# A change to a kernel

A Trainium2 kernel in raw Bass. Each change is traced through the code before it is run; then its result is given, and at the end why.

## The inputs

From the reference program:

~~~python
kernel_name = 'mk_gnn_preln_d4_gnn_r8_96d3c5'
~~~

The reference program's inputs, by name, type and shape:

~~~text
x: float32 [12500, 64]
src: int32 [200000]
dst: int32 [200000]
edge_attr_3: float32 [200000, 3]
L0_gnn_W: float32 [8, 64, 64]
L0_gnn_root: float32 [64, 64]
L0_gnn_gamma: float32 [64]
L0_gnn_beta: float32 [64]
L1_gnn_W_l: float32 [64, 64]
L1_gnn_W_r: float32 [64, 64]
L1_gnn_att: float32 [64]
L1_gnn_bias: float32 [64]
L2_gnn_W0: float32 [64, 64]
L2_gnn_b0: float32 [64]
L2_gnn_W1: float32 [64, 64]
L2_gnn_b1: float32 [64]
L2_gnn_W2: float32 [64, 64]
L2_gnn_b2: float32 [64]
L3_gnn_W: float32 [64, 128]
L3_gnn_b: float32 [64]
~~~

## The kernel

This version passes the check below. Parts that the changes do not touch are left out, as marked.

~~~python
import concourse.bass as bass
from concourse import mybir
from contextlib import ExitStack
def gnn_stack_kernel(
    nc, x, src, dst, edge_attr, W0, root, gamma, beta, W_l, W_r, att, bias1,
    gW0, gb0, gW1, gb1, gW2, gb2, W3, b3, out,
):
    fp32 = mybir.dt.float32
    bf16 = mybir.dt.bfloat16
    fp32r = mybir.dt.float32r
    i32 = mybir.dt.int32
    ALU = mybir.AluOpType
    ACT = mybir.ActivationFunctionType
    AX = mybir.AxisListType.X
    P = 128
    N, F = x.shape
    E = src.shape[0]
    D = edge_attr.shape[1]
    KS = W0.shape[0]
    T = (N + P - 1) // P
    TF = N // P
    NR = N - TF * P
    J = 4
    S = 8
    SD = 4
    GE = J * P
    NG = -(-E // (GE * S)) * S
    IT = NG // S
    NB = -(-NG * J // P)
    CH = NB * P
    EB = E // (P * P)
    ER = (E - EB * P * P) // P
    EL = E - EB * P * P - ER * P
    BG = 28
    BC = BG * J
    NBLK = NG // BG
    TG = 7
    NT = T // TG
    TS = 2 * TG
    NS = T // TS
    assert NBLK * BG == NG and NBLK % 2 == 0 and 2 * BG % S == 0 and BG > 2 * S
    assert TS * NS == T and NT % 2 == 0 and KS == 2 ** D and D == 3 and 2 * F == P
    BIG = 1.0e30
    EPS = 1e-5
    SLOPE = 0.2
    spline_tab = nc.dram_tensor("spline_tab", (T * P, F), fp32).ap()
    gat_tab = nc.dram_tensor("gat_tab", (T * P, 2 * F), fp32).ap()
    sum_tab = nc.dram_tensor("sum_tab", (T * P, 3 * F), bf16).ap()
    dst_rows = nc.dram_tensor("dst_rows", (CH * P,), fp32).ap()
    bounds_dram = nc.dram_tensor("bounds_dram", (NB * P // J * 2,), i32).ap()
    ctx = ExitStack()
    with ctx:
        def sb(name, shape, dt=fp32):
            return ctx.enter_context(nc.sbuf_tensor(name, shape, dt))
        def pb(name, cols):
            return ctx.enter_context(nc.psum_tensor(name, [P, cols], fp32))
        def sem(name):
            return ctx.enter_context(nc.semaphore(name))
        X = sb("X", [P, T * F])
        H = sb("H", [P, T * F])
        A = sb("A", [P, T * F])
        R = sb("R", [P, T * F])
        Q = sb("Q", [P, T * 3 * F], bf16)
        Xv, Hv, Av, Rv = (a[:, :].rearrange("p (t f) -> p t f", f=F) for a in (X, H, A, R))
# ... lines 65 to 72 left out
        gath_sum = gath[:, :].bitcast(bf16).rearrange("p (s j c) -> p s j c", s=S, j=J)[:, :, :, 0:3 * F]
        ident = sb("ident", [P, P])
        ones = sb("ones", [P, P])
        iota_row = sb("iota_row", [P, P])
# ... lines 77 to 108 left out
        wmin = H[:, NB * P:2 * NB * P].rearrange("p (b e) -> p b e", b=NB)
        hat = Q[:, 0:NG * J * D * 4].bitcast(fp32).rearrange("p (c d w) -> p c d w", d=D, w=2)
        z = R[:, 0:2 * J * KS * F].rearrange("p (w j c) -> p w j c", w=2, j=J)
        o = 2 * J * KS * F
        zt = R[:, o:o + GE]
        o += GE
        hat2 = R[:, o:o + 4 * J].rearrange("p (j a b) -> p j a b", a=2, b=2)
        hat8 = R[:, o + 4 * J:o + 12 * J].rearrange("p (j a b) -> p j a b", a=2, b=4)
        Q32 = Q[:, :].bitcast(fp32)
        dst_bc = Q32[:, 0:SD * GE].rearrange("p (s e) -> p s e", s=SD)
        o = SD * GE
        neg = Q32[:, o:o + GE]
        sT = Q32[:, o + GE:o + 3 * GE]
        o += 3 * GE
        em, pr, prT = (Q32[:, o + k * GE:o + (k + 1) * GE] for k in range(3))
        floor = sb("floor", [P, 1])
        neg_max = sb("neg_max", [P, 1])
        diff = sb("diff", [P, 1])
        gmax = sb("gmax", [P, 1])
        edge_count = sb("edge_count", [P, 4])
        decay = sb("decay", [P, 4])
        row_sum = sb("row_sum", [P, 4])
        ones_r = sb("ones_r", [P, 2], fp32r)
        one_hot = sb("one_hot", [P, 4 * GE], fp32r)
        oh32r = one_hot[:, 0:GE].rearrange("p (j n) -> p j n", j=J)
        oh32 = one_hot[:, 0:GE].bitcast(fp32).rearrange("p (j n) -> p j n", j=J)
        oT = one_hot[:, :]
        oT32 = one_hot[:, :].bitcast(fp32)
        xr_hi = sb("xr_hi", [P, 2 * F], fp32r)
        xr_lo = sb("xr_lo", [P, 2 * F], fp32r)
        oh16 = sb("oh16", [P, GE], bf16)
        oh16v = oh16[:, :].rearrange("p (j n) -> p j n", j=J)
        psA = pb("psA", 1024)
        psB = pb("psB", 1024)
        psCD = pb("psCD", 1024)
        psC, psD = psCD[:, 0:512], psCD[:, 512:1024]
        psE = pb("psE", 1024)
        ps_turned, ps_product = (psA, psB), (psCD, psE)
        loaded_edges = sem("loaded_edges")
        loaded_nodes = sem("loaded_nodes")
        loaded_params = sem("loaded_params")
        raw_clear = sem("raw_clear")
        pool_const = sem("pool_const")
        pool_step = sem("pool_step")
        rows_float = sem("rows_float")
        rows_stored = sem("rows_stored")
        set_t = sem("set_t")
        set_e = sem("set_e")
        bounds_ready = sem("bounds_ready")
        bounds_stored = sem("bounds_stored")
        bounds_loaded = sem("bounds_loaded")
        link_sem = sem("link_sem")
        node_act = sem("node_act")
        node_vec = sem("node_vec")
        layer_in = sem("layer_in")
        layer_sem = sem("layer_sem")
        rows_ready = sem("rows_ready")
        high_ready = sem("high_ready")
        rest_ready = sem("rest_ready")
        middle_ready = sem("middle_ready")
        piece_split = sem("piece_split")
        oh16_ready = sem("oh16_ready")
        sum16_ready = sem("sum16_ready")
        bn_ask = sem("bn_ask")
        bn_sum = sem("bn_sum")
        table_rows = sem("table_rows")
        table_ready = sem("table_ready")
        staged = sem("staged")
        prod_t = sem("prod_t")
        prod_te = sem("prod_te")
        prod_m = sem("prod_m")
        prod_me = sem("prod_me")
        w_ready = sem("w_ready")
        list_ready = sem("list_ready")
        block_copied = sem("block_copied")
        gathered = [sem(f"gathered{s}") for s in range(S)]
        slot_free = [sem(f"slot_free{s}") for s in range(S)]
        bc_ready = [sem(f"bc_ready{s}") for s in range(SD)]
        bc_free = [sem(f"bc_free{s}") for s in range(SD)]
        hat2_ready = sem("hat2_ready")
        hat8_ready = sem("hat8_ready")
        z_ready = sem("z_ready")
        oh_ready = [sem(f"oh_ready{j}") for j in range(J)]
        oh_used = [sem(f"oh_used{j}") for j in range(J)]
        zt_ready = sem("zt_ready")
        spline_sum = sem("spline_sum")
        spline_added = sem("spline_added")
        mask_ready = sem("mask_ready")
        xr_ready = sem("xr_ready")
        s_ready = sem("s_ready")
        sT_ready = sem("sT_ready")
        e_ready = sem("e_ready")
        neg_ready = sem("neg_ready")
        gmax_ready = sem("gmax_ready")
# ... lines 203 to 215 left out
        SPLINE, GAT, GCN, SAGE = 0, 1, 2, 5
        G_ROOT, G_GAT, G_GCN, G_SAGE = 0, NT, 2 * NT, 5 * NT
        def vec(k, cols=F):
            return vecs[:, k * F:k * F + cols]
        def over_tiles(ap):
            return ap.unsqueeze(1).to_broadcast([P, T, F])
        def over_features(ap):
            return ap.unsqueeze(2).to_broadcast([P, T, F])
        def wait_apart(eng, register, semaphore, target):
            eng.reg_mov(register, target)
            eng.wait_ge(loaded_edges, 16 * 9)
            eng.wait_ge(semaphore, register)
        def group_bounds(eng, i, regs):
            eng.load(regs, bounds[0:1, bass.ds(i * 2 * S, 2 * S)])
        def tiles(eng, regs, s):
            lo = eng.snap(regs[2 * s], min_val=0, max_val=T - 1)
            hi = eng.snap(regs[2 * s + 1], min_val=1, max_val=T)
            return eng.Fori(lo, hi)
        def registers(eng, name, n):
            regs = [eng.alloc_register(f"{name}{k}") for k in range(n)]
            for r in regs:
                eng.reg_mov(r, 0)
            return regs
        def shift(eng, regs, value):
            for k in range(len(regs) - 1, 0, -1):
                eng.reg_mov(regs[k], regs[k - 1])
            eng.reg_mov(regs[0], value)
        def ring(v, back, slots, stride, width=None):
            return bass.ds(((v + (slots - back) % slots) & (slots - 1)) * stride, width or stride)
        def this_visit(eng, visit):
            return eng.snap(visit, min_val=1, max_val=NG * T + LAG)
        LAG = 4
        def piece(a, c):
            return a[:, c * TS:(c + 1) * TS, :]
        @block.sync
        def _(sp):
            sp.wait_ge(raw_clear, 1)
            for raw, lst in ((raw_dst, dst), (raw_src, src)):
                full = EB * P * P
                sp.dma_start(raw[:, 0:EB, :], lst[0:full].rearrange("(b r e) -> r b e", b=EB, r=P)).then_inc(loaded_edges, 16)
                sp.dma_start(raw[0:ER, EB, :], lst[full:full + ER * P].rearrange("(r e) -> r e", e=P)).then_inc(loaded_edges, 16)
                sp.dma_start(raw[ER:ER + 1, EB, 0:EL], lst[full + ER * P:E].rearrange("(r e) -> r e", r=1)).then_inc(loaded_edges, 16)
            ea = edge_attr.rearrange("e d -> (e d)")
            full = EB * P * P * D
            sp.dma_start(raw_att[:, 0:EB, :], ea[0:full].rearrange("(b r e) -> r b e", b=EB, r=P)).then_inc(loaded_edges, 16)
            sp.dma_start(raw_att[0:ER, EB, :], ea[full:full + ER * P * D].rearrange("(r e) -> r e", r=ER)).then_inc(loaded_edges, 16)
            sp.dma_start(raw_att[ER:ER + 1, EB, 0:EL * D], ea[full + ER * P * D:E * D].rearrange("(r e) -> r e", r=1)).then_inc(loaded_edges, 16)
            sp.dma_start(Xv[:, 0:TF, :], x[0:TF * P, :].rearrange("(t p) f -> p t f", p=P)).then_inc(loaded_nodes, 16)
            sp.dma_start(Xv[0:NR, TF, :], x[TF * P:N, :]).then_inc(loaded_nodes, 16)
            sp.wait_ge(rows_float, 1)
            sp.dma_start(dst_rows.rearrange("(b r e) -> r b e", b=NB, r=P), rawf_dst).then_inc(rows_stored, 16)
            sp.wait_ge(bounds_ready, 1)
            sp.dma_start(bounds_dram.rearrange("(b g) -> b g", b=NB), bnd_i[:, :]).then_inc(bounds_stored, 16)
            sp.wait_ge(bounds_stored, 16)
            sp.dma_start(bounds[:, :], bounds_dram.rearrange("(a g) -> a g", a=1)).then_inc(bounds_loaded, 16)
            def dst_pass():
                with sp.Fori(0, IT) as i:
                    for s in range(S):
                        sp.wait_ge(bc_free[s % SD], i * (S // SD) + (s // SD + 1))
                        row = dst_rows[bass.ds(i * (S * GE) + s * GE, GE)]
                        sp.dma_start(dst_bc[:, s % SD, :],
                                     row.rearrange("(a e) -> a e", a=1).to_broadcast([P, GE])).then_inc(bc_ready[s % SD], 16)
            sp.wait_ge(table_rows, 1)
            sp.dma_start(spline_tab.rearrange("(t p) f -> p t f", p=P), Hv).then_inc(table_ready, 16)
            sp.wait_ge(table_rows, 2)
            rows = gat_tab.rearrange("(t p) (a f) -> p t a f", p=P, a=2)
            for a in range(2):
                sp.dma_start(rows[:, :, a, :], Av).then_inc(table_ready, 16)
            sp.wait_ge(rows_stored, 16)
            dst_pass()
            split_rows = sum_tab.rearrange("(t p) c -> p t c", p=P)
            Qrows = Q[:, :].rearrange("p (t c) -> p t c", t=T)
            def store_pieces(before):
                for c in range(NS):
                    sp.wait_ge(piece_split, before + (c + 1))
                    piece = slice(c * TS, (c + 1) * TS)
                    sp.dma_start(split_rows[:, piece, :], Qrows[:, piece, :]).then_inc(table_ready, 16)
            with sp.Fori(0, 3) as layer:
                store_pieces(layer * NS)
            store_pieces(3 * NS)
            sp.wait_ge(out_ready, 1)
            sp.dma_start(out[0:TF * P, :].rearrange("(t p) f -> p t f", p=P), Xv[:, 0:TF, :]).then_inc(stored, 16)
            sp.dma_start(out[TF * P:N, :], Xv[0:NR, TF, :]).then_inc(stored, 16)
            sp.wait_ge(stored, 32)
        @block.gpsimd
        def _(pool):
            nc.gpsimd.memset(ident[:, :], 0.0).then_inc(pool_step, 1)
            nc.gpsimd.memset(ones[:, :], 1.0).then_inc(pool_step, 1)
            nc.gpsimd.iota(iota_row[:, :], [[1, P]], base=0, channel_multiplier=0,
                           allow_small_or_imprecise_dtypes=True).then_inc(pool_step, 1)
            nc.gpsimd.iota(tile_base[:, :], [[P, T]], base=0, channel_multiplier=0,
                           allow_small_or_imprecise_dtypes=True).then_inc(pool_step, 1)
            nc.gpsimd.iota(node_no[:, :], [[P, T]], base=0, channel_multiplier=1,
                           allow_small_or_imprecise_dtypes=True).then_inc(pool_step, 1)
            pool.wait_ge(pool_step, 5)
            nc.gpsimd.affine_select(out=ident[:, :], in_=ident[:, :], compare_op=ALU.not_equal, fill=1.0,
                                    base=0, pattern=[[-1, P]], channel_multiplier=1).then_inc(pool_const, 1)
            pool_count = pool.alloc_register("pool_count")
            def copy_block(half, block):
                nc.gpsimd.tensor_copy(idx_block[:, half * BC:(half + 1) * BC], srci[:, bass.ds(block * BC, BC)]).then_inc(block_copied, 1)
            def edge_pass(table, dest, before, done, early, tables_stored):
                wait_apart(pool, pool_count, table_ready, tables_stored)
                with pool.Fori(0, NBLK // 2) as i:
                    for h in range(2):
                        wait_apart(pool, pool_count, block_copied, i * 2 + (before + h + 1))
                        for k in range(BG):
                            s = (h * BG + k) % S
                            if k == S:
                                copy_block(1 - h, i * 2 + (h + 1))
                            wait_apart(pool, pool_count, slot_free[s],
                                       i * (2 * BG // S) + (done + (h * BG + k) // S + 1 + (early if s >= LAG else 0)))
                            for j in range(J):
                                c = h * BC + k * J + j
                                nc.gpsimd.indirect_dma_start(
                                    out=dest[:, s, j, :], out_offset=None, in_=table,
                                    in_offset=bass.IndirectOffsetOnAxis(ap=idx_block[:, c:c + 1], axis=0),
                                ).then_inc(gathered[s], 16)
            pool.wait_ge(list_ready, 1)
            copy_block(0, 0)
            edge_pass(spline_tab, gath_spline, SPLINE * NBLK, SPLINE * IT, 1, 16)
            edge_pass(gat_tab, gath_gat, GAT * NBLK, GAT * IT, 2, 48)
            with pool.Fori(0, 3) as layer:
                edge_pass(sum_tab, gath_sum, layer * NBLK + GCN * NBLK, layer * IT + GCN * IT, 2, layer * (16 * NS) + (48 + 16 * NS))
            edge_pass(sum_tab, gath_sum, SAGE * NBLK, SAGE * IT, 2, 48 + 4 * 16 * NS)
        @block.scalar
        def _(act):
            def bc(v, n=F):
                return v.rearrange("(a f) -> a f", a=1).to_broadcast([P, n])
            for k, v in ((GAM, gamma), (BET, beta), (ATT, att), (B1, bias1), (GB, gb0), (GB + 1, gb1), (GB + 2, gb2), (B3, b3)):
                act.dma_start(vec(k), bc(v)).then_inc(loaded_params, 16)
            act.dma_start(w_spline[:, :].rearrange("p (k o) -> p k o", o=F),
                          W0.rearrange("(k s) c o -> (s c) k o", s=2)).then_inc(loaded_params, 16)
            act.dma_start(w_root[:, :], root).then_inc(loaded_params, 16)
            act.dma_start(w_gat[:, 0:F], W_l).then_inc(loaded_params, 16)
            act.dma_start(w_gat[:, F:2 * F], W_r).then_inc(loaded_params, 16)
            for k, w in enumerate((gW0, gW1, gW2)):
                act.dma_start(w_gcn[:, k * F:(k + 1) * F], w).then_inc(loaded_params, 16)
            act.dma_start(w3_raw[:, :], W3).then_inc(loaded_params, 16)
            for a in range(2):
                act.dma_start(att_col[a * F:(a + 1) * F, :], att.rearrange("(f a) -> f a", a=1)).then_inc(loaded_params, 16)
            steps = [0]
            def node_step(src_ap, dst_ap, func):
                steps[0] += 1
                act.wait_ge(node_vec, steps[0])
                nc.scalar.activation(dst_ap, src_ap, func).then_inc(node_act, 1)
            def layernorm_steps():
                node_step(R[:, :], H[:, :], ACT.Square)
                node_step(s2[:, :], s2[:, :], ACT.Sqrt)
            def split_steps(rows, rest, before, pieces):
                act.wait_ge(rows_ready, before + 1)
                for c in range(NS + 1):
                    if c < NS:
                        nc.scalar.activation(piece(Qv[:, :, 0, :], c), piece(rows, c), ACT.Copy).then_inc(high_ready, 1)
                    if c > 0:
                        act.wait_ge(rest_ready, pieces + c)
                        nc.scalar.activation(piece(Qv[:, :, 1, :], c - 1), piece(rest, c - 1), ACT.Copy).then_inc(middle_ready, 1)
            def stage_tiles(parts, first, func=ACT.Copy):
                K = sum(p.shape[2] for p in parts)
                with act.Fori(0, NT // 2) as i:
                    for w in range(2):
                        to = stage[:, w * TG * P:w * TG * P + TG * K].rearrange("p (t k) -> p t k", k=K)
                        act.wait_ge(prod_t, i * 2 + (first + w + 1))
                        at = 0
                        for part in parts:
                            k = part.shape[2]
                            nc.scalar.activation(to[:, :, at:at + k], part[:, bass.ds(i * (2 * TG) + w * TG, TG), :],
                                                 func).then_inc(staged, 1)
                            at += k
            regs = [act.alloc_register(f"act_bound{k}") for k in range(2 * S)]
            visit = act.alloc_register("act_visit")
            act.reg_mov(visit, 0)
            layernorm_steps()
            act.wait_ge(bounds_loaded, 16)
            def spline_visit():
                act.reg_add(visit, visit, 1)
                v = this_visit(act, visit)
                act.wait_ge(spline_sum, visit)
                nc.scalar.activation(edge_count[:, ring(v, 1, 4, 1)], psE[:, ring(v, 1, 2, GE, 1)], ACT.Copy)
                nc.scalar.activation(zt, psA[:, ring(v, 1, 2, GE)], ACT.Copy).then_inc(zt_ready, 1)
            with act.Fori(0, IT) as i:
                group_bounds(act, i, regs)
# ... lines 397 to 411 left out
            def gat_visit(t):
# ... lines 413 to 416 left out
                for part, rows in ((xr_hi, Hv), (xr_lo, Rv)):
                    nc.scalar.activation(part[:, :].rearrange("p (a f) -> p a f", a=2),
                                         rows[:, bass.ds(t, 1), :].to_broadcast([P, 2, F]), ACT.Copy).then_inc(xr_ready, 1)
                act.wait_ge(pT_ready, visit)
                nc.scalar.activation(prT, psC[:, 0:GE], ACT.Copy).then_inc(pT_moved, 1)
                act.wait_ge(diff_ready, visit)
                c = ring(v, 2, 4, 1)
                nc.scalar.activation(decay[:, c], diff[:, :], ACT.Exp)
                nc.scalar.activation(pr, em, ACT.Exp, bias=neg_max[:, :], accum_out=row_sum[:, c]).then_inc(p_ready, 1)
                nc.scalar.activation(neg, oT32[:, ring(v, 1, 4, GE)], ACT.Copy, bias=-BIG, scale=BIG).then_inc(neg_ready, 1)
            with act.Fori(0, IT) as i:
                group_bounds(act, i, regs)
# ... lines 429 to 434 left out
            with act.Fori(0, 3) as layer:
                act.wait_ge(layer_in, layer + 2)
                stage_tiles([Hv], layer * NT + G_GCN, ACT.Relu)
                split_steps(Rv, Hv, layer, layer * NS)
# ... lines 439 to 443 left out
        def _(pe):
# ... lines 445 to 449 left out
            for n, (rows, k) in enumerate(jobs):
                if n >= 2:
                    pe.wait_ge(set_e, n - 1)
                nc.tensor.transpose(psA[:, (n % 2) * 512:(n % 2) * 512 + P], rows, ident[:, :]).then_inc(set_t, 1)
            nc.tensor.transpose(psB[0:NB, 0:P], cmm[:, 0:NB], ident[:, :]).then_inc(set_t, 1)
            nc.tensor.transpose(psB[0:NB, 512:512 + P], cmm[:, NB:2 * NB], ident[:, :]).then_inc(set_t, 1)
            pe.wait_ge(loaded_params, 16 * 18)
            nc.tensor.transpose(psC[:, 0:F], w3_raw[:, :], ident[0:F, 0:F]).then_inc(set_t, 1)
            pe_count = pe.alloc_register("pe_count")
            def product(K, weights, NW, first, parts=1, staged_before=None):
                with pe.Fori(0, NT // 2) as i:
                    for w in range(2):
                        wait_apart(pe, pe_count, staged, i * (2 * parts) + (staged_before + (w + 1) * parts))
                        for k in range(TG):
                            at = w * TG * P + k * K
                            ins = nc.tensor.transpose(ps_turned[w][0:K, k * P:(k + 1) * P], stage[:, at:at + K], ident[:, :])
                        ins.then_inc(prod_t, 1)
                    for w in range(2):
                        pe.wait_ge(prod_te, i * 2 + (first + w + 1))
                        for k in range(TG):
                            at = w * TG * P + k * P
                            ins = nc.tensor.matmul(ps_product[w][:, k * NW:(k + 1) * NW], hT[0:K, at:at + P], weights,
                                                   start=True, stop=True)
                        ins.then_inc(prod_m, 1)
            regs = [pe.alloc_register(f"pe_bound{k}") for k in range(2 * S)]
            visit = pe.alloc_register("pe_visit")
            pe.reg_mov(visit, 0)
            pe.wait_ge(bounds_loaded, 16)
            def spline_visit(w):
# ... lines 479 to 492 left out
                for k in range(KS // 2):
                    ins = nc.tensor.matmul(psCD[:, ring(v, 1, 2, GE, F)], zt[:, k * P:(k + 1) * P], w_spline[:, k * F:(k + 1) * F],
                                           start=(k == 0), stop=(k == KS // 2 - 1))
                ins.then_inc(spline_sum, 1)
            pe.wait_ge(visits_init, 1)
            with pe.Fori(0, IT) as i:
# ... lines 499 to 506 left out
            for n in range(2):
                pe.wait_ge(bn_ask, n + 1)
                nc.tensor.matmul(psC[:, 0:F], ones[:, :], bn[:, n * F:(n + 1) * F], start=True, stop=True).then_inc(bn_sum, 1)
            product(F, w_gat[:, :], 2 * F, G_GAT, staged_before=NT)
            pe.reg_mov(visit, 0)
# ... lines 512 to 515 left out
            def gat_visit(s):
                pe.reg_add(visit, visit, 1)
                pe.reg_add(next_visit, visit, 1)
                pe.reg_add(twice, twice, 2)
                shift(pe, slots, s * J * P)
                v = this_visit(pe, visit)
                pair = ring(v, 0, 2, GE)
                pe.wait_ge(p_ready, visit)
                for j in range(J):
                    ins = nc.tensor.transpose(psC[:, j * P:(j + 1) * P], pr[:, j * P:(j + 1) * P], ident[:, :])
                ins.then_inc(pT_ready, 1)
                pe.wait_ge(xr_ready, twice)
                pe.wait_ge(sT_ready, visit)
                onehot = oT[:, ring(v, 0, 4, GE)]
                nc.tensor.matmul(psA[:, pair], xr_hi[:, :], onehot, start=True, stop=False)
                nc.tensor.matmul(psA[:, pair], xr_lo[:, :], onehot, start=False, stop=False)
                for j in range(J):
                    ins = nc.tensor.matmul(psA[:, bass.ds((v & 1) * GE + j * P, P)], gath_gat[:, s, j, :], ident[:, :],
                                           start=False, stop=(j == J - 1))
                ins.then_inc(s_ready, 1)
                pe.wait_ge(sT_ready, next_visit)
                pe.wait_ge(gmax_ready, visit)
                nc.tensor.matmul(psB[:, 0:GE], att_mat[:, :], sT[:, ring(v, 1, 2, GE)],
                                 start=True, stop=True).then_inc(e_ready, 1)
                pe.wait_ge(pT_moved, visit)
                pe.wait_ge(att_added, visit)
                for j in range(J):
                    o = pe.snap(slots[3], min_val=0, max_val=(S - 1) * J * P)
                    ins = nc.tensor.matmul(psD[:, 0:F], prT[:, j * P:(j + 1) * P], gath[:, bass.ds(o + j * P, F)],
                                           start=(j == 0), stop=(j == J - 1))
                ins.then_inc(att_sum, 1)
            pe.wait_ge(visits_init, 2)
            with pe.Fori(0, IT) as i:
                group_bounds(pe, i, regs)
                for s in range(S):
                    pe.wait_ge(gathered[s], (i + (GAT * IT + 1)) * (16 * J))
                    with tiles(pe, regs, s):
                        gat_visit(s)
            with pe.Fori(0, LAG):
                gat_visit(0)
            pe.reg_mov(visit, 0)
            def sum_pass(done):
                with pe.Fori(0, IT) as i:
                    group_bounds(pe, i, regs)
                    for s in range(S):
                        pe.wait_ge(gathered[s], (i + done + 1) * (16 * J))
                        with tiles(pe, regs, s):
                            pe.reg_add(visit, visit, 1)
                            pe.wait_ge(oh16_ready, visit)
                            for j in range(J):
                                for part in range(3):
                                    ins = nc.tensor.matmul(psD[:, 0:F], oh16v[:, j, :], gath_sum[:, s, j, part * F:(part + 1) * F],
                                                           start=(j == 0 and part == 0), stop=(j == J - 1 and part == 2))
                            ins.then_inc(sum16_ready, 1)
            with pe.Fori(0, 3) as layer:
                wait_apart(pe, pe_count, w_ready, layer + 1)
                product(F, w_cur[:, :], F, layer * NT + G_GCN, staged_before=layer * NT + 2 * NT)
                sum_pass(layer * IT + GCN * IT)
            sum_pass(SAGE * IT)
            product(2 * F, w3[:, :], F, G_SAGE, parts=2, staged_before=5 * NT)
        @block.vector
        def _(dve):
            chain = [0]
            def link(ins):
                chain[0] += 1
                ins.then_inc(link_sem, 1)
                dve.wait_ge(link_sem, chain[0])
            V = nc.vector
            V.memset(raw_dst[:, EB, :], -1)
            V.memset(raw_src[:, EB, :], 0)
            V.memset(Xv[:, TF, :], 0.0)
            V.memset(raw_att[:, EB, :], 0.0).then_inc(raw_clear, 1)
            dve.wait_ge(loaded_edges, 16 * 9)
            V.tensor_copy(rawf_src, raw_src)
            link(V.tensor_copy(rawf_dst, raw_dst))
            link(V.tensor_scalar(wmin, rawf_dst, 0.0, 2.0 * N, ALU.is_lt, ALU.mult))
            link(V.tensor_tensor(wmin, wmin, rawf_dst, ALU.add))
            V.tensor_reduce(cmm[:, 0:NB], wmin, AX, ALU.min)
            V.tensor_reduce(cmm[:, NB:2 * NB], rawf_dst, AX, ALU.max).then_inc(rows_float, 1)
            for n in range((2 + D) * NB):
                b = n % NB
                ps = psA[:, (n % 2) * 512:(n % 2) * 512 + P]
                at = slice(b * P, (b + 1) * P)
                dve.wait_ge(set_t, n + 1)
# ... lines 600 to 606 left out
            dve.wait_ge(set_e, (2 + D) * NB)
            V.tensor_copy(srci[:, NBLK * BC:(NBLK + 1) * BC], srci[:, 0:BC]).then_inc(list_ready, 1)
            link(V.tensor_scalar(hat[:, :, :, 0], hat[:, :, :, 1], -1.0, 1.0, ALU.mult, ALU.add))
            dve.wait_ge(set_t, (2 + D) * NB + 2)
            bf = bnd_f[:, :].rearrange("b (g w) -> b g w", w=2)
            bi = bnd_i[:, :].rearrange("b (g w) -> b g w", w=2)
            V.tensor_reduce(bf[:, :, 0], psB[0:NB, 0:P].rearrange("b (g j) -> b g j", j=J), AX, ALU.min)
            link(V.tensor_reduce(bf[:, :, 1], psB[0:NB, 512:512 + P].rearrange("b (g j) -> b g j", j=J), AX, ALU.max))
            link(V.tensor_scalar(bf[:, :, 0], bf[:, :, 0], float(T * P - 1), None, ALU.min))
            link(V.tensor_tensor(bf[:, :, 1], bf[:, :, 1], bf[:, :, 0], ALU.max))
# ... lines 617 to 626 left out
            link(V.memset(cnt[:, :], 0.0))
            for semaphore in slot_free + bc_free + [prod_t, prod_t]:
                V.engine_nop().then_inc(semaphore, 1)
            asked = [0]
            def ask_act(ins):
                asked[0] += 1
                ins.then_inc(node_vec, 1)
                dve.wait_ge(node_act, asked[0])
            def layernorm_relu():
                link(V.tensor_reduce(s1[:, :], Xv, AX, ALU.add))
                link(V.tensor_scalar(s1[:, :], s1[:, :], 1.0 / F, None, ALU.mult))
                ask_act(V.tensor_tensor(Rv, Xv, over_features(s1[:, :]), ALU.subtract))
                link(V.tensor_reduce(s2[:, :], Hv, AX, ALU.add))
                ask_act(V.tensor_scalar(s2[:, :], s2[:, :], 1.0 / F, EPS, ALU.mult, ALU.add))
                link(V.reciprocal(s2[:, :], s2[:, :]))
                return V.scalar_tensor_tensor(Hv, Rv, 0.0, over_features(s2[:, :]), ALU.max, ALU.mult)
            regs = [dve.alloc_register(f"dve_bound{k}") for k in range(2 * S)]
            visit = dve.alloc_register("dve_visit")
            dve.reg_mov(visit, 0)
            def free_slot(s):
                V.engine_nop().then_inc(slot_free[s], 1)
            dve.wait_ge(loaded_nodes, 32)
            layernorm_relu().then_inc(table_rows, 1)
# ... lines 650 to 654 left out
            for a in (psA, psCD, psE):
                V.memset(a[:, :], 0.0)
            for semaphore in oh_used + [spline_sum, spline_added]:
                V.engine_nop().then_inc(semaphore, 1)
            V.engine_nop().then_inc(visits_init, 1)
            then = registers(dve, "dve_tile", 5)
            def spline_visit(t, chunk_col):
                dve.reg_add(visit, visit, 1)
                shift(dve, then, t)
                for j in range(J):
                    dve.wait_ge(oh_used[j], visit)
                    if chunk_col is None:
                        V.tensor_scalar(oh32r[:, j, :], iota_row[:, :], 0.0, None, ALU.mult).then_inc(oh_ready[j], 1)
                    else:
                        V.tensor_scalar(oh32r[:, j, :], iota_row[:, :], tile_base[:, bass.ds(t, 1)],
                                        dstf[:, bass.ds(chunk_col + j, 1)], ALU.add, ALU.is_equal).then_inc(oh_ready[j], 1)
                dve.wait_ge(spline_sum, visit)
                dve.wait_ge(spline_added, visit)
# ... lines 673 to 675 left out
                V.tensor_tensor(o_t, o_t, psCD[:, ring(v, 2, 2, GE, F)].unsqueeze(1), ALU.add)
                V.tensor_tensor(c_t, c_t, edge_count[:, ring(v, 2, 4, 1)], ALU.add).then_inc(spline_added, 1)
            def give_back(s):
                free_slot((s - LAG) % S)
            with dve.Fori(0, IT) as i:
                group_bounds(dve, i, regs)
                for s in range(S):
                    col = i * (S * J) + s * J
                    h3 = hat[:, bass.ds(col, J), :, :]
                    V.tensor_tensor(hat2, h3[:, :, 1, :].unsqueeze(3).to_broadcast([P, J, 2, 2]),
                                    h3[:, :, 0, :].unsqueeze(2).to_broadcast([P, J, 2, 2]), ALU.mult).then_inc(hat2_ready, 1)
                    dve.wait_ge(hat2_ready, i * S + (s + 1))
                    V.tensor_tensor(hat8, h3[:, :, 2, :].unsqueeze(3).to_broadcast([P, J, 2, 4]),
# ... lines 689 to 703 left out
            def product_steps(first, K, evac):
                with dve.Fori(0, NT // 2) as i:
                    for w in range(2):
                        dve.wait_ge(prod_t, i * 2 + (first + w + 3))
                        V.tensor_copy(hT[0:K, w * TG * P:(w + 1) * TG * P], ps_turned[w][0:K, 0:TG * P]).then_inc(prod_te, 1)
                    for w in range(2):
                        dve.wait_ge(prod_m, i * 2 + (first + w + 1))
                        evac(bass.ds(i * (2 * TG) + w * TG, TG), ps_product[w])
# ... lines 712 to 718 left out
            def root_out(tiles, ps):
                at = Av[:, tiles, :]
                V.tensor_tensor(at, at, ps[:, 0:TG * F].rearrange("p (t f) -> p t f", f=F), ALU.add)
            product_steps(G_ROOT, F, root_out)
            link(V.engine_nop())
            V.tensor_reduce(bn[:, 0:F], Av.rearrange("p t f -> p f t"), AX, ALU.add).then_inc(bn_ask, 1)
            dve.wait_ge(bn_sum, 1)
            link(V.tensor_scalar(bn[:, 2 * F:3 * F], psC[:, 0:F], 1.0 / N, None, ALU.mult))
            link(V.tensor_tensor(Av, Av, over_tiles(bn[:, 2 * F:3 * F]), ALU.subtract))
            V.tensor_scalar(Av[:, T - 1, :], Av[:, T - 1, :], pad_mask[:, 0:1], None, ALU.mult)
            ask_act(V.engine_nop())
            V.tensor_reduce(bn[:, F:2 * F], Hv.rearrange("p t f -> p f t"), AX, ALU.add).then_inc(bn_ask, 1)
            dve.wait_ge(bn_sum, 2)
            ask_act(V.tensor_scalar(bn[:, 3 * F:4 * F], psC[:, 0:F], 1.0 / N, EPS, ALU.mult, ALU.add))
# ... lines 733 to 741 left out
            def gat_out(tiles, ps):
                ps = ps[:, 0:TG * 2 * F].rearrange("p (t a f) -> p t a f", a=2, f=F)
                V.tensor_copy(Av[:, tiles, :], ps[:, :, 0, :])
                V.tensor_copy(Rv[:, tiles, :], ps[:, :, 1, :])
            product_steps(G_GAT, F, gat_out)
            V.engine_nop().then_inc(table_rows, 1)
            link(V.engine_nop())
            link(V.tensor_tensor(H[:, :], A[:, :], R[:, :], ALU.add))
# ... lines 750 to 763 left out
            V.tensor_scalar(oT.rearrange("p (a n) -> p a n", n=P), iota_row[:, :].unsqueeze(1).to_broadcast([P, 4 * J, P]),
                            0.0, None, ALU.mult)
            for semaphore in (s_ready, sT_ready, e_ready, p_ready, neg_ready, att_sum):
                V.engine_nop().then_inc(semaphore, 1)
            V.engine_nop().then_inc(visits_init, 1)
            link(V.engine_nop())
            dve.reg_mov(visit, 0)
            for r in then:
                dve.reg_mov(r, 0)
            def gat_visit(t, row):
                dve.reg_add(visit, visit, 1)
                shift(dve, then, t)
                v = this_visit(dve, visit)
                onehot, old = ring(v, 0, 4, GE), ring(v, 1, 2, GE)
                if row is None:
                    V.tensor_scalar(oT[:, onehot], dst_bc[:, 0, :], -2.0, None, ALU.is_equal).then_inc(mask_ready, 1)
                else:
                    V.tensor_scalar(oT[:, onehot], row, node_no[:, bass.ds(t, 1)], None, ALU.is_equal).then_inc(mask_ready, 1)
                dve.wait_ge(loaded_edges, 16 * 9)
                dve.wait_ge(neg_ready, visit)
                dve.wait_ge(e_ready, visit)
                V.tensor_tensor_reduce(out=em, in0=psB[:, 0:GE], in1=neg, scale=1.0,
                                       scalar=-3.0e38, op0=ALU.add, op1=ALU.max, accum_out=gmax[:, :]).then_inc(gmax_ready, 1)
                dve.wait_ge(s_ready, visit)
                V.tensor_scalar(sT[:, old], psA[:, old], floor[:, 0:1], None, ALU.max).then_inc(sT_ready, 1)
                dve.wait_ge(gmax_ready, visit)
                m_t = mx[:, bass.ds(dve.snap(then[2], min_val=0, max_val=T - 1), 1)]
                V.tensor_scalar(neg_max[:, :], gmax[:, :], m_t, -1.0, ALU.max, ALU.mult).then_inc(new_max, 1)
                dve.wait_ge(att_sum, visit)
                u = dve.snap(then[4], min_val=0, max_val=T - 1)
                c = ring(v, 4, 4, 1)
                l_t, o_t = den[:, bass.ds(u, 1)], Av[:, bass.ds(u, 1), :]
                V.scalar_tensor_tensor(l_t, l_t, decay[:, c], row_sum[:, c], ALU.mult, ALU.add)
                dve.wait_ge(new_max, visit)
                V.tensor_tensor(diff[:, :], m_t, neg_max[:, :], ALU.add).then_inc(diff_ready, 1)
                V.scalar_tensor_tensor(o_t, o_t, decay[:, c], psD[:, 0:F].unsqueeze(1), ALU.mult, ALU.add).then_inc(att_added, 1)
                dve.wait_ge(diff_ready, visit)
                V.tensor_scalar(m_t, neg_max[:, :], -1.0, None, ALU.mult).then_inc(max_kept, 1)
            with dve.Fori(0, IT) as i:
                group_bounds(dve, i, regs)
                for s in range(S):
                    dve.wait_ge(bc_ready[s % SD], (i * (S // SD) + (s // SD + 1)) * 16)
                    with tiles(dve, regs, s) as t:
                        gat_visit(t, dst_bc[:, s % SD, :])
                    V.engine_nop().then_inc(bc_free[s % SD], 1)
                    give_back(s)
            with dve.Fori(0, LAG) as t:
                gat_visit(t, None)
            for s in range(LAG):
                give_back(s)
            dve.reg_add(visit, visit, 1)
            dve.wait_ge(loaded_edges, 16 * 9)
            dve.wait_ge(neg_ready, visit)
            link(V.engine_nop())
            link(V.reciprocal(s1[:, :], den[:, :]))
            link(V.tensor_tensor(Av, Av, over_features(s1[:, :]), ALU.mult))
            link(V.tensor_tensor(X[:, :], X[:, :], A[:, :], ALU.add))
            layernorm_relu().then_inc(layer_in, 1)
            dve.reg_mov(visit, 0)
            def sum_pass():
                with dve.Fori(0, IT) as i:
                    group_bounds(dve, i, regs)
                    for s in range(S):
                        col = i * (S * J) + s * J
                        with tiles(dve, regs, s) as t:
                            dve.reg_add(visit, visit, 1)
                            V.scalar_tensor_tensor(oh16v, iota_row[:, :].unsqueeze(1).to_broadcast([P, J, P]),
                                                   tile_base[:, bass.ds(t, 1)],
                                                   dstf[:, bass.ds(col, J)].unsqueeze(2).to_broadcast([P, J, P]),
                                                   ALU.add, ALU.is_equal).then_inc(oh16_ready, 1)
                            dve.wait_ge(sum16_ready, visit)
                            V.tensor_tensor(Av[:, bass.ds(t, 1), :], Av[:, bass.ds(t, 1), :], psD[:, 0:F].unsqueeze(1), ALU.add)
                        free_slot(s)
            def split_rows(rows, rest, pieces):
                for c in range(NS + 1):
                    if c < NS:
                        dve.wait_ge(high_ready, pieces + (c + 1))
                        V.tensor_tensor(piece(rest, c), piece(rows, c), piece(Qv[:, :, 0, :], c), ALU.subtract).then_inc(rest_ready, 1)
                    if c > 0:
                        dve.wait_ge(middle_ready, pieces + c)
                        V.tensor_tensor(piece(Qv[:, :, 2, :], c - 1), piece(rest, c - 1), piece(Qv[:, :, 1, :], c - 1),
                                        ALU.subtract).then_inc(piece_split, 1)
            LINKS = 5
            with dve.Fori(0, 3) as layer:
                count = [0]
                def layer_link(ins):
                    count[0] += 1
                    ins.then_inc(layer_sem, 1)
                    dve.wait_ge(layer_sem, layer * LINKS + count[0])
                V.tensor_copy(w_cur[:, :], w_gcn[:, bass.ds(layer * F, F)]).then_inc(w_ready, 1)
                def gcn_out(tiles, ps):
                    ps = ps[:, 0:TG * F].rearrange("p (t f) -> p t f", f=F)
                    V.tensor_tensor(Rv[:, tiles, :], ps,
                                    dinv[:, tiles].unsqueeze(2).to_broadcast([P, TG, F]), ALU.mult)
                product_steps(layer * NT + G_GCN, F, gcn_out)
                V.engine_nop().then_inc(rows_ready, 1)
                layer_link(V.engine_nop())
                layer_link(V.tensor_copy(A[:, :], R[:, :]))
                split_rows(Rv, Hv, layer * NS)
                sum_pass()
                layer_link(V.engine_nop())
                layer_link(V.tensor_tensor(Av, Av, over_features(dinv[:, :]), ALU.mult))
                V.tensor_tensor(Hv, Av, over_tiles(vecs[:, bass.ds(layer * F + GB * F, F)]), ALU.add).then_inc(layer_in, 1)
                layer_link(V.engine_nop())
                assert count[0] == LINKS
            link(V.scalar_tensor_tensor(X[:, :], H[:, :], 0.0, X[:, :], ALU.max, ALU.add))
            layernorm_relu().then_inc(rows_ready, 1)
            link(V.engine_nop())
            split_rows(Hv, Rv, 3 * NS)
            V.tensor_tensor(Xv, Xv, over_tiles(vec(B3)), ALU.add)
            link(V.memset(A[:, :], 0.0))
            sum_pass()
            link(V.engine_nop())
            V.tensor_tensor(Av, Av, over_features(rdeg[:, :]), ALU.mult).then_inc(layer_in, 1)
            def sage_out(tiles, ps):
                at = Xv[:, tiles, :]
                V.tensor_tensor(at, at, ps[:, 0:TG * F].rearrange("p (t f) -> p t f", f=F), ALU.add)
            product_steps(G_SAGE, 2 * F, sage_out)
            V.engine_nop().then_inc(out_ready, 1)
_INS = ['x', 'src', 'dst', 'edge_attr_3', 'L0_gnn_W', 'L0_gnn_root', 'L0_gnn_gamma', 'L0_gnn_beta', 'L1_gnn_W_l',
        'L1_gnn_W_r', 'L1_gnn_att', 'L1_gnn_bias', 'L2_gnn_W0', 'L2_gnn_b0', 'L2_gnn_W1', 'L2_gnn_b1', 'L2_gnn_W2',
        'L2_gnn_b2', 'L3_gnn_W', 'L3_gnn_b']
def kernel(**inputs):
# ... lines 887 to 892 left out
    for name in _INS:
        a = _np.ascontiguousarray(inputs[name])
        arrays[f"in_{name}_dram"] = a
        args.append(nc.dram_tensor(f"in_{name}_dram", a.shape, _mybir.dt.from_np(a.dtype), kind="ExternalInput").ap())
    out = nc.dram_tensor("out_0_dram", inputs["x"].shape, _mybir.dt.float32, kind="ExternalOutput").ap()
# ... lines 898 to 901 left out
~~~

## The check

Each version is built for the chip and then run in the instruction-level simulator with its race detector on. The run must end, and the outputs must be finite and agree with the reference within bounds. A version can fail by a data race, a semaphore race, a deadlock, NaN or inf, wrong values, a read of memory that it has not written, or a refusal by the build. The simulator fills memory that was never written with NaN and refuses most reads of bytes that still belong to an earlier tile.

## Change 1, to the kernel above

~~~diff
--- before.py
+++ after.py
@@ -136,10 +136,11 @@
         oT32 = one_hot[:, :].bitcast(fp32)
         xr_hi = sb("xr_hi", [P, 2 * F], fp32r)
         xr_lo = sb("xr_lo", [P, 2 * F], fp32r)
-        oh16 = sb("oh16", [P, GE], bf16)
-        oh16v = oh16[:, :].rearrange("p (j n) -> p j n", j=J)
-        psA = pb("psA", 1024)
-        psB = pb("psB", 1024)
+        SV = 4
+        oh16 = R[:, 0:SV * GE // 2].bitcast(bf16)
+        row_part = sb("row_part", [P, F])
+        psAB = pb("psAB", 2048)
+        psA, psB = psAB[:, 0:1024], psAB[:, 1024:2048]
         psCD = pb("psCD", 1024)
         psC, psD = psCD[:, 0:512], psCD[:, 512:1024]
         psE = pb("psE", 1024)
@@ -169,6 +170,8 @@
         piece_split = sem("piece_split")
         oh16_ready = sem("oh16_ready")
         sum16_ready = sem("sum16_ready")
+        sum_added = sem("sum_added")
+        parts_added = sem("parts_added")
         bn_ask = sem("bn_ask")
         bn_sum = sem("bn_sum")
         table_rows = sem("table_rows")
@@ -335,8 +338,8 @@
             edge_pass(spline_tab, gath_spline, SPLINE * NBLK, SPLINE * IT, 1, 16)
             edge_pass(gat_tab, gath_gat, GAT * NBLK, GAT * IT, 2, 48)
             with pool.Fori(0, 3) as layer:
-                edge_pass(sum_tab, gath_sum, layer * NBLK + GCN * NBLK, layer * IT + GCN * IT, 2, layer * (16 * NS) + (48 + 16 * NS))
-            edge_pass(sum_tab, gath_sum, SAGE * NBLK, SAGE * IT, 2, 48 + 4 * 16 * NS)
+                edge_pass(sum_tab, gath_sum, layer * NBLK + GCN * NBLK, layer * IT + GCN * IT, layer + 3, layer * (16 * NS) + (48 + 16 * NS))
+            edge_pass(sum_tab, gath_sum, SAGE * NBLK, SAGE * IT, 6, 48 + 4 * 16 * NS)
         @block.scalar
         def _(act):
             def bc(v, n=F):
@@ -561,11 +564,12 @@
                         pe.wait_ge(gathered[s], (i + done + 1) * (16 * J))
                         with tiles(pe, regs, s):
                             pe.reg_add(visit, visit, 1)
+                            v = this_visit(pe, visit)
                             pe.wait_ge(oh16_ready, visit)
                             for j in range(J):
-                                for part in range(3):
-                                    ins = nc.tensor.matmul(psD[:, 0:F], oh16v[:, j, :], gath_sum[:, s, j, part * F:(part + 1) * F],
-                                                           start=(j == 0 and part == 0), stop=(j == J - 1 and part == 2))
+                                hot = oh16[:, bass.ds((v & (SV - 1)) * GE + j * P, P)]
+                                ins = nc.tensor.matmul(psAB[:, ring(v, 0, SV, 512, 3 * F)], hot, gath_sum[:, s, j, :],
+                                                       start=(j == 0), stop=(j == J - 1))
                             ins.then_inc(sum16_ready, 1)
             with pe.Fori(0, 3) as layer:
                 wait_apart(pe, pe_count, w_ready, layer + 1)
@@ -820,20 +824,47 @@
             link(V.tensor_tensor(X[:, :], X[:, :], A[:, :], ALU.add))
             layernorm_relu().then_inc(layer_in, 1)
             dve.reg_mov(visit, 0)
+            adds = dve.alloc_register("dve_adds")
+            dve.reg_mov(adds, 0)
+            for semaphore in [sum16_ready] * (SV - 1) + [sum_added]:
+                V.engine_nop().then_inc(semaphore, 1)
+            late = dve.alloc_register("dve_late")
+            dve.reg_mov(late, 0)
+            def add_sum(count, back):
+                dve.reg_add(adds, adds, 1)
+                u = dve.snap(then[back], min_val=0, max_val=T - 1)
+                v = this_visit(dve, count)
+                dve.wait_ge(sum16_ready, count)
+                dve.wait_ge(sum_added, adds)
+                V.tensor_reduce(row_part[:, :], psAB[:, ring(v, SV - 1, SV, 512, 3 * F)].rearrange("p (s f) -> p f s", f=F),
+                                AX, ALU.add).then_inc(parts_added, 1)
+                dve.wait_ge(parts_added, adds)
+                V.tensor_tensor(Av[:, bass.ds(u, 1), :], Av[:, bass.ds(u, 1), :], row_part[:, :].unsqueeze(1),
+                                ALU.add).then_inc(sum_added, 1)
             def sum_pass():
+                V.memset(psAB[:, :].rearrange("p (w c) -> p w c", w=SV)[:, :, 0:3 * F], 0.0)
+                for r in then:
+                    dve.reg_mov(r, 0)
                 with dve.Fori(0, IT) as i:
                     group_bounds(dve, i, regs)
                     for s in range(S):
                         col = i * (S * J) + s * J
                         with tiles(dve, regs, s) as t:
                             dve.reg_add(visit, visit, 1)
-                            V.scalar_tensor_tensor(oh16v, iota_row[:, :].unsqueeze(1).to_broadcast([P, J, P]),
+                            shift(dve, then, t)
+                            v = this_visit(dve, visit)
+                            V.scalar_tensor_tensor(oh16[:, ring(v, 0, SV, GE)].rearrange("p (j n) -> p j n", j=J),
+                                                   iota_row[:, :].unsqueeze(1).to_broadcast([P, J, P]),
                                                    tile_base[:, bass.ds(t, 1)],
                                                    dstf[:, bass.ds(col, J)].unsqueeze(2).to_broadcast([P, J, P]),
                                                    ALU.add, ALU.is_equal).then_inc(oh16_ready, 1)
-                            dve.wait_ge(sum16_ready, visit)
-                            V.tensor_tensor(Av[:, bass.ds(t, 1), :], Av[:, bass.ds(t, 1), :], psD[:, 0:F].unsqueeze(1), ALU.add)
-                        free_slot(s)
+                            add_sum(visit, SV - 1)
+                        give_back(s)
+                for k in range(SV - 1):
+                    dve.reg_add(late, visit, k + 1)
+                    add_sum(late, SV - 2 - k)
+                for s in range(LAG):
+                    give_back(s)
             def split_rows(rows, rest, pieces):
                 for c in range(NS + 1):
                     if c < NS:
~~~

### Trace

1. Hunks in order.
- Buffers: `oh16` becomes a bf16 view of `R[:, 0:1024]`, four slots of GE=512. `row_part` [P, 64] is new. `psA` and `psB` become halves of `psAB`, 2048 columns, four banks.
- Semaphores: `sum_added`, `parts_added`.
- Pool: `early` for the sum passes becomes `layer + 3`, then 6.
- PE `sum_pass`: 192-column matmuls into bank `v & 3` of `psAB`, hot slot `v & 3`, 4 matmuls per visit instead of 12.
- DVE: prefill of three on `sum16_ready` and one on `sum_added`, `add_sum`, a memset of `psAB` at pass start, reset of `then`, delayed adds, `give_back` for `free_slot`, three late adds and four give-backs at the end.

2. Space and shapes. PSUM columns are 2048 + 1024 + 1024 = 4096, exactly 16 KiB. SBUF loses 1 KiB and gains 256 B. A matmul output of 192 fp32 is 768 B at a bank start, inside one bank. Stationary `hot` is [128, 128] bf16 and moving `gath_sum[:, s, j, :]` is [128, 192] bf16. `tensor_reduce` has one PSUM input and a [P, F] output. All are legal under the Trainium skill's PSUM page.

3. Accumulation flags. `start=(j == 0)` begins a group of four in its own bank; another visit's group sits in another bank until four visits later. The three parts, formerly summed in PSUM, are summed by the reduce over `"p (s f) -> p f s"`. The arithmetic is equivalent.

4. Ring numbers. At visit v, DVE reads bank `(v + 1) & 3`, the bank of v-3. v=4 reads bank 1, filled by visit 1. The wait is `sum16_ready >= 4`: three prefilled plus PE visit 1. v=20 needs 17 PE visits and reads bank 1 = 17 & 3. The tile is `then[3]` after the shift, three visits back. These agree.

5. Could PE overwrite a bank still being read? Bank v-3 is next written at v+1, after `oh16_ready >= v+1`. DVE issues that increment after `dve.wait_ge(parts_added, adds)` has seen the reduce complete. Closed; concurrent PE visits v-2 to v use the other banks.

6. Could DVE overwrite a hot slot in use? Slot v was used by v-4, and visit v-1 waited for `sum16_ready >= v-1`, which is PE visit v-4. Closed.

7. Late adds. With V visits done, counts V+1, V+2, V+3 use `then[2]`, `then[1]`, `then[0]` and need PE visits V-2, V-1, V. The last wait equals the total V+3, so there is no hang. The shared `sum16_ready` is safe too: PE increments only after `oh16_ready`, which the DVE queue issues after the prefill nops.

8. Pool counts. Each lagged pass gives slots 4..7 IT+1 increments. After spline and GAT they hold 1 + 2(IT+1) = 2IT+3; the first GCN gather needs 2IT+1+3 = 2IT+4, met by the give-back at s=0. SAGE needs 5IT+7 against 5IT+6 plus one. DVE at s=0 needs only earlier PE visits, so no cycle appears. Slots 0..3 need 2IT+1 and hold that. The lines forming the upper bound are left out; with at least one visit per group, the give-back of s-4 follows four visits and the PE read is complete.

9. `R` as hot storage. In a GCN layer `Rv` is copied to A under `layer_link`, and ACT's reads finish before `high_ready`. DVE's subtractions from it precede `rest_ready`, which ACT waits for before the `middle_ready` that DVE awaits. In SAGE, the last read of `Rv` as `rest` is followed by `link(V.memset(A...))`. The next `gcn_out` writes R after the late adds proved all PE visits complete. Closed.

10. `psAB` across phases. Product transposes into `psA`/`psB` are complete before the memset through `prod_t`; their evacuation precedes `prod_te`, PE's matmuls and `prod_m`. PE's first sum matmul follows `oh16_ready`, behind the memset on DVE's queue. The next layer's transposes wait for `staged`, which follows `layer_in`. The SAGE wait on ACT falls in left-out lines.

11. First visit of a pass on DVE itself. The sequence is `V.memset(psAB...)`, register moves, `scalar_tensor_tensor` to `oh16`, then `add_sum(visit, 3)`. With visit=1, adds=1 the reduce reads bank (1+1)&3 = 2, which the memset just wrote. Does either wait prove the memset complete? `sum16_ready >= 1` is met by the three nops issued before the first pass. `sum_added >= 1` is met by its nop, also earlier. The memset has no `then_inc` or `link`. `oh16_ready` is waited for only by PE, and PE's answer would be the fourth increment, which is not required.

12. Does one intervening op order them? The Trainium skill's VectorE page says its DRAIN does not make a same-engine read-after-write safe. It reports that an intervening DVE op removed the measured staleness, but it names the semaphore as what a compiler needs. That is a chip observation, not a recorded ordering for the detector. The spline setup differs: its nops on `spline_sum` and `spline_added` come after its PSUM memsets, so the first waits there cover them. Here the nops stand on the wrong side.

13. Visit 2 for comparison: `sum_added >= 2` needs visit 1's add, behind the memset in the queue, so banks 3 and 0 are covered. Only the first read is open. Later passes repeat it: after V visits both counters stand at their final values, and visit V+1 needs `sum16_ready >= V+1` against V+3 and a `sum_added` already reached.

14. `row_part`: the reduce waits for the preceding add through `sum_added`, and the add waits for the reduce through `parts_added`. `Av` additions are chained by `sum_added`; their first access follows `layer_link` or `link`. No fault here.

15. Weighing. Ring, counts, aliasing and values hold. The pass-start memset of `psAB` against the first `tensor_reduce` of bank 2 has no semaphore path on any schedule, and the first GCN layer meets it at once. The forecast is a reported data race; the remaining doubt is whether the detector accepts the in-order queue and the intervening instruction as an ordering.

Verdict before the run: it fails with a data race (chance of passing: 27 in 100).

### Result

The version failed with a data race.

~~~text
RaceCondition: Single-core race (core 0)
READ(psAB) without proper synchronization with prior op WRITE(psAB) which is DVE instruction #10040, but this READ is only synchronized with DVE instructions through #10037.
Prior Instruction I-10412 : DVE Memset out=[dt.float32@psAB_set:[[2048, 128], [512, 4], [1, 192]]] mode=Const constant=0 
Current Instruction I-10475 : DVE TensorReduce out=[dt.float32@row_part_set:[[64, 128], [1, 64]]] in=[dt.float32@psAB_set:R[DVE_tmp_10484][[2048, 128], [1, 64], [64, 3]]] op=AluOpType.add axis=AxisListType.X  update:S[parts_added]++1
~~~

## Trying a fix

Step 11 found it. DVE instruction #10040 is `V.memset(psAB...)`; I-10475 is the first `V.tensor_reduce`, after whose waits DVE is synchronized with its own instructions only through #10037. The old nops satisfy both. Each pass's memset must itself supply a counted `sum_added` increment, because the next three passes repeat the gap.

~~~diff
--- before.py
+++ after.py
@@ -843,5 +843,7 @@
                                 ALU.add).then_inc(sum_added, 1)
             def sum_pass():
-                V.memset(psAB[:, :].rearrange("p (w c) -> p w c", w=SV)[:, :, 0:3 * F], 0.0)
+                dve.reg_add(adds, adds, 1)
+                V.memset(psAB[:, :].rearrange("p (w c) -> p w c", w=SV)[:, :, 0:3 * F], 0.0).then_inc(sum_added, 1)
+                V.engine_nop().then_inc(parts_added, 1)
                 for r in then:
                     dve.reg_mov(r, 0)
~~~

At the first pass `adds` becomes 1, the memset raises `sum_added` to 2, and the nop raises `parts_added` to 1. The first reduce then waits for 2, which needs the memset; the reduce brings `parts_added` to its awaited 2. Every later pass keeps `sum_added` one above `adds` before an add, so no wait hangs. The register count also works inside the layer loop. A hidden race in the lagged ring or the left-out lines remains the main risk. Chance of passing: 86 in 100.

The patched version passed the check.

The patched version passed, so the memset's counted increment closes the race at the start of every pass; it was not run on a chip. It cures the fault: the first `tensor_reduce` of a pass waits for that pass's memset. The lagged adds, the ring and the 192-column matmuls stay, at the price of one `V.engine_nop()` per pass. That nop does not order the memset; it keeps `parts_added` level with `adds`. The increment need not sit on the memset itself, as the try has it: an awaited increment of a DVE engine instruction (not a sequencer one such as a plain nop) after the memset covers it too, as visit 1's add does for visit 2 in step 13.

## Why change 1 failed

The deciding rule comes from the message: a place in the DVE queue does not order a read after a write, and an awaited increment or an explicit drain must cover the write. Before the change `sum_pass` had no memset to cover: each read of `psD` waited for its own PE visit, whose first matmul had `start=True`.

Harm on a chip is unclear. The Trainium skill's VectorE page says DRAIN does not make a same-engine read-after-write safe, but that one intervening DVE op removed the measured staleness. Here the `oh16` `scalar_tensor_tensor` lies between, and this PSUM case was not run.

The trace in hindsight. The trace's forecast of a data race was right. Steps 11 and 12 decided it, and both hold. The recounts agree: at visit 20 the read is bank 1, the first GCN gather on slots 4 to 7 needs 2IT+4 against 2IT+3 held, and SAGE needs 5IT+7 against 5IT+6. The result settles the doubt in steps 12 and 15: the detector takes neither queue order nor the intervening instruction as an ordering. Step 13's claim that later passes repeat the gap follows from the code but was not shown by itself, since the report names one pair. Step 8 leans on left-out bounds lines, and step 10 leaves the SAGE wait on ACT open; the pass of the patched version showed no fault at either.

To carry over. When a delayed read on DVE is given prefilled semaphores, check at the first trip of each pass whether the awaited count can be met by increments issued before the buffer's initialising write; if it can, make the wait need an increment of that write or of a DVE engine instruction (not a sequencer one such as a plain nop) after it.
